# A change to a kernel

A Trainium2 kernel in Tile. Each change is traced through the code before it is run; then its result is given, and at the end why.

## The inputs

From the reference program:

~~~python
kernel_name = 'mk_adj_resnorm_d4_adj_128_860c49'
~~~

The reference program's inputs, by name, type and shape:

~~~text
x: float32 [2708, 128]
adj: float32 [2708, 2708]
L1_gnn_msg_w: float32 [128, 256]
L1_gnn_msg_b: float32 [128]
L1_gnn_upd_w: float32 [128, 256]
L1_gnn_upd_b: float32 [128]
L1_gnn_ln_w: float32 [128]
L1_gnn_ln_b: float32 [128]
L2_gnn_W: float32 [128, 128]
L2_gnn_b: float32 [128]
L2_gnn_gamma: float32 [128]
L2_gnn_beta: float32 [128]
L3_gnn_w1: float32 [4, 128, 128]
L3_gnn_w2: float32 [4, 128, 128]
L3_gnn_a: float32 [4, 128]
L3_gnn_Wlin: float32 [4, 128, 128]
L3_gnn_w: float32 [512, 128]
~~~

## The kernel

This version passes the check below. Parts that the changes do not touch are left out, as marked.

~~~python
from contextlib import ExitStack
import concourse.bass as bass
import concourse.tile as tile
from concourse import mybir
from concourse.bass import ds
from concourse.masks import make_identity
from concourse._compat import with_exitstack
FP = mybir.dt.float32
AF = mybir.ActivationFunctionType
ALU = mybir.AluOpType
AX = mybir.AxisListType
PSUM = bass.MemoryType.PSUM
P = 128
# ... lines 14 to 22 left out
I32 = mybir.dt.int32
# ... lines 24 to 26 left out
HD = HEADS * D
# ... lines 28 to 35 left out
BLOCKS3 = [
# ... lines 37 to 40 left out
KINDS = sorted({g for g, _ in BLOCKS3})
BASE3 = [4 * sum(g * j for g, j in BLOCKS3[:b]) for b in range(len(BLOCKS3))]
CHUNK3 = [4 * sum(j for _, j in BLOCKS3[:b]) for b in range(len(BLOCKS3) + 1)]
NB3 = len(BLOCKS3)
# ... lines 45 to 59 left out
def gnn_resnorm_kernel(
    ctx: ExitStack,
# ... lines 62 to 80 left out
):
# ... lines 82 to 94 left out
    def column(pool, src, name):
        t = pool.tile([P, 1], FP, name=name)
        nc.scalar.dma_start(t, src.unsqueeze(1))
# ... lines 98 to 102 left out
    def over_blocks(row):
        return row.unsqueeze(1).to_broadcast((P, NBLK, D))
    def layernorm(pool, h, dst):
# ... lines 106 to 108 left out
        nc.vector.tensor_reduce(red, h, AX.X, ALU.add)
        nc.vector.tensor_scalar(red, red, 1.0 / D, None, ALU.mult)
        nc.vector.tensor_tensor(
            h, h, red.unsqueeze(2).to_broadcast((P, NBLK, D)), ALU.subtract
        )
        nc.scalar.activation(sq, h, AF.Square)
        nc.vector.tensor_reduce(rstd, sq, AX.X, ALU.add)
# ... lines 116 to 118 left out
        nc.vector.tensor_tensor(
            dst, h, rstd.unsqueeze(2).to_broadcast((P, NBLK, D)), ALU.mult
# ... lines 121 to 162 left out
    keep = ctx.enter_context(tc.tile_pool(name="keep", bufs=1))
# ... lines 164 to 170 left out
    RW = HD + D + HEADS
    t2_dram = tables.tile([NBLK * P, RW], FP, name="t2_dram")
    ls = keep.tile([P, NBLK, LW], FP, name="ls")
    idx = keep.tile([P, NBLK, SLOTS], I32, name="idx")
    perm = keep.tile([P, NBLK], I32, name="perm")
    flag = keep.tile([P, 1], I32, name="flag")
# ... lines 177 to 180 left out
    idx3 = keep.tile([P, CHUNK3[NB3]], I32, name="idx3")
    val3 = keep.tile([P, CHUNK3[NB3]], FP, name="val3")
    rank = keep.tile([P, NBLK], I32, name="rank")
    node3 = keep.tile([P, NB3, 2], FP, name="node3")
    nc.gpsimd.memset(node3, 0.0)
    to3 = keep.tile([P, NB3], I32, name="to3")
    in32 = keep.tile([P, 1], FP, name="in32")
# ... lines 188 to 207 left out
    def rsqrt(small, n, count, v):
# ... lines 209 to 211 left out
        yi, ti = y.bitcast(I32), t.bitcast(I32)
        nc.vector.tensor_scalar(ti, v.bitcast(I32), 1, None, ALU.arith_shift_right)
        yield
        nc.vector.tensor_scalar(yi, ti, -1.0, float(0x5F3759DF), ALU.mult, ALU.add)
# ... lines 216 to 236 left out
    def deviation(small, n, count, h, sums, newton=True):
# ... lines 238 to 240 left out
        for j in range(count):
            nc.scalar.activation(
                junk[0:n], h[:, j, :], AF.Square, bias=sums[:, j : j + 1],
                accum_out=var[0:n, j : j + 1],
# ... lines 245 to 254 left out
    def normalised(small, n, count, h, sums, dst, newton=True):
# ... lines 256 to 264 left out
    graph = ExitStack()
# ... lines 266 to 268 left out
    with ExitStack() as layer:
        ring = layer.enter_context(tc.tile_pool(name="ring", bufs=RING))
        work = layer.enter_context(tc.tile_pool(name="work", bufs=1))
        small = layer.enter_context(tc.tile_pool(name="small", bufs=2))
        engine = mybir.EngineType
        hand = ExitStack()
        part = ExitStack()
        sums_ps = part.enter_context(tc.tile_pool(name="sums_ps", bufs=7, space=PSUM))
        hand.enter_context(tc.manual_schedule(engines={engine.DVE}))
# ... lines 278 to 288 left out
        places_i = work.tile([P, CAND], I32, name="places_i")
        nc.gpsimd.iota(places_i, pattern=[[-256, CAND]], base=256 * CAND, channel_multiplier=0)
        places = work.tile([P, CAND], FP, name="places")
        nc.vector.tensor_copy(places, places_i)
        node_i = work.tile([P, NBLK], I32, name="node_i")
        nc.gpsimd.iota(node_i, pattern=[[P, NBLK]], base=0, channel_multiplier=1)
# ... lines 295 to 298 left out
        for b in range(NBLK):
            nc.gpsimd.memset(caps[:, b : b + 1], float(CAPS[b]))
# ... lines 301 to 319 left out
        def clear_diagonal(part, n):
            nc.gpsimd.affine_select(
                out=part, in_=part, compare_op=ALU.not_equal, fill=0.0, base=0,
                pattern=[[-1, n]], channel_multiplier=1,
            )
        def count_and_sum(b, rows):
# ... lines 326 to 340 left out
            nc.scalar.activation(
                junk[0:n, :], rows[0:n, :], AF.Sign, accum_out=cnt[0:n, b : b + 1]
            )
        def extract(b, rows):
# ... lines 345 to 366 left out
            nc.vector.tensor_scalar(
                junk[0:n], cv[0:n], LOW, None, ALU.is_ge, ALU.add,
                accum_out=wrong[0:n, b, 1:2],
# ... lines 370 to 373 left out
            nc.vector.tensor_reduce(
                high[0:n, b : b + 1], cv[0:n].rearrange("p (s e) -> p s e", e=8)[:, :, 0],
                AX.X, ALU.max,
# ... lines 377 to 395 left out
        def ranking(g):
# ... lines 397 to 400 left out
            nc.vector.tensor_scalar(
                nkey, node[:, b0:b1], -1.0, float(b0 * P + rows - 1), ALU.mult, ALU.add
# ... lines 403 to 416 left out
            for b in range(nb):
                junk = work.tile([P, N], I8, name="junk")
                nc.scalar.activation(
                    junk[:, 0:rows], key_all, AF.Sign, bias=nkey[:, b : b + 1],
                    accum_out=above[g][:, b : b + 1],
# ... lines 422 to 428 left out
        def lists(b0, b1):
# ... lines 430 to 432 left out
            code = small.tile(shape, I32, name=f"code{nb}", tag="code", bufs=1)
            seg = small.tile(shape, I32, name=f"seg{nb}", tag="seg", bufs=1)
            low = small.tile(shape, I32, name=f"low{nb}", tag="low", bufs=1)
# ... lines 436 to 443 left out
            nc.vector.tensor_scalar(seg, seg, -1.0, float(CAND), ALU.mult, ALU.add)
            nc.vector.tensor_scalar(seg, seg, 3, None, ALU.arith_shift_right)
            nc.vector.tensor_scalar(seg, seg, float(NSEG - 1), 0.0, ALU.min, ALU.max)
            cols = rows[:, :, SLOTS + 1 : 2 * SLOTS]
            nc.vector.scalar_tensor_tensor(cols, seg, float(SEGW), low, ALU.mult, ALU.add)
            nc.vector.tensor_scalar(cols, cols, float(N - 1), 0.0, ALU.min, ALU.max)
            nc.vector.scalar_tensor_tensor(cols, v1, 0.0, cols, ALU.is_gt, ALU.mult)
            nc.vector.tensor_scalar(
                seg, seg, float(SPAN), float(127 - TOP), ALU.mult, ALU.add
# ... lines 453 to 486 left out
        def load3(b):
            k, j = BLOCKS3[b]
# ... lines 489 to 502 left out
        def spread(b, po, c0):
            g, j = BLOCKS3[b]
            c, q = P // g, 4 * j
            e = g * c
            for i, k0 in enumerate((0, SLOTS)):
                part = mine.tile([P, g, c], FP, name=f"spread{g}", tag="spread", bufs=2)
                nc.vector.tensor_tensor(
                    part,
                    lists3[:, b % 6, k0 : k0 + c].unsqueeze(1).to_broadcast((P, g, c)),
                    of_row[g].unsqueeze(2).to_broadcast((P, g, c)),
# ... lines 513 to 525 left out
            nc.vector.tensor_scalar(bad[0:n], node3[0:n, b, 0:1], float(c - 1), None, ALU.is_gt)
            nc.vector.scalar_tensor_tensor(
                bad[0:n], node3[0:n, b, 0:1], 1.0, bad[0:n], ALU.is_lt, ALU.add
            )
        kinds = small.tile([P, 32], I32, name="kinds", bufs=1)
        nc.gpsimd.iota(kinds, pattern=[[1, 32]], base=0, channel_multiplier=0)
        row_i = small.tile([P, 1], I32, name="row_i", bufs=1)
        nc.gpsimd.iota(row_i, pattern=[[1, 1]], base=0, channel_multiplier=1)
        four_i = small.tile([P, 4], I32, name="four_i", bufs=1)
        nc.gpsimd.iota(four_i, pattern=[[-32, 4]], base=0, channel_multiplier=1)
        four = small.tile([P, 4], FP, name="four", bufs=1)
        more4 = small.tile([P, 4], FP, name="more4", bufs=1)
        nc.vector.tensor_scalar(more4, four_i, 0.0, None, ALU.is_ge)
        nc.vector.scalar_tensor_tensor(four, four_i, 32.0, more4, ALU.is_lt, ALU.mult)
        nc.vector.tensor_scalar(row_i, row_i, 31, None, ALU.bitwise_and)
        nc.vector.tensor_copy(in32, row_i)
        of_row, of_chunk = {}, {}
        for g in KINDS:
            j = 32 // g
            u = small.tile([P, j, g], FP, name=f"u{g}", tag="u")
            nc.vector.tensor_scalar(
                u.rearrange("p j g -> p (j g)"), kinds[:, 0 : j * g], in32, None, ALU.is_equal
            )
            of_row[g] = keep.tile([P, g], FP, name=f"of_row{g}")
            nc.vector.tensor_reduce(of_row[g], u.rearrange("p j g -> p g j"), AX.X, ALU.add)
            w = small.tile([P, j], FP, name=f"w{g}", tag="w")
            nc.vector.tensor_reduce(w, u, AX.X, ALU.add)
            of_chunk[g] = keep.tile([P, j, 4], FP, name=f"of_chunk{g}")
            nc.vector.tensor_tensor(
                of_chunk[g], w.unsqueeze(2).to_broadcast((P, j, 4)),
                four.unsqueeze(1).to_broadcast((P, j, 4)), ALU.mult,
# ... lines 557 to 587 left out
        for b in range(SPLIT):
# ... lines 589 to 596 left out
            if b == SPLIT - 2:
                nc.vector.tensor_scalar(wrong[:, :, 4], diag, 0.0, None, ALU.is_lt)
# ... lines 599 to 611 left out
        nc.vector.tensor_scalar(zero, deg, 0.0, None, ALU.is_equal)
# ... lines 613 to 617 left out
        def layer0(b0, count, n):
# ... lines 619 to 621 left out
            for j in range(count):
# ... lines 623 to 626 left out
                nc.vector.scalar_tensor_tensor(
                    h[0:n, j, 0:f1], accs0[k][0:n, c0 : c0 + f1], deg[0:n, jb : jb + 1],
                    xs[0:n, jb, 0:f1], ALU.mult, ALU.add,
                    **({} if two else {"accum_out": sums[0:n, j : j + 1]}),
                )
                if two:
# ... lines 633 to 636 left out
                    nc.vector.tensor_reduce(sums[0:n, j : j + 1], h[0:n, j, :], AX.X, ALU.add)
            sums, v = sums[0:n, 0:count], var[0:n, 0:count]
            nc.vector.tensor_scalar(sums, sums, -1.0 / D, None, ALU.mult)
            for j in range(count):
                junk = small.tile([P, D], BF, name="ln_junk")
                nc.scalar.activation(
                    junk[0:n], h[0:n, j, :], AF.Square, bias=sums[:, j : j + 1],
                    accum_out=v[:, j : j + 1],
# ... lines 645 to 692 left out
        part.close()
        hand.close()
# ... lines 695 to 706 left out
        def messages(b, x_s, three):
# ... lines 708 to 730 left out
            for c0, c1 in chunks_of(kk):
# ... lines 732 to 739 left out
                nc.vector.tensor_tensor(
                    mk, mk, s_ps[0:n].unsqueeze(1).to_broadcast((n, kc, D)), ALU.add
# ... lines 742 to 748 left out
        def update(b, x_s, x_st, parts):
# ... lines 750 to 769 left out
            nc.vector.scalar_tensor_tensor(
                h, h, 1.0, x_s[0:n, 1, :], ALU.mult, ALU.add, accum_out=s0
# ... lines 772 to 774 left out
            nc.vector.scalar_tensor_tensor(
                h, h, rstd[0:n, 0:1], x_b[0:n], ALU.mult, ALU.add, accum_out=s1
# ... lines 777 to 785 left out
        def transposed(b, rows, cleared=False):
            r0, n = BLOCKS[b]
            junk = work.tile([P, N], I8, name="junk")
            nc.scalar.activation(
                junk[0:n, :], rows[0:n, :], AF.Relu, scale=-1.0,
                accum_out=wrong[0:n, b, 0:1],
# ... lines 792 to 821 left out
                        )
        accs2 = []
        b_row = row_on_all(keep, l2_b, "b_row")
        gamma_row = row_on_all(keep, gamma, "gamma_row")
        beta_row = row_on_all(keep, beta, "beta_row")
        def layer2(k):
            b, n = TURNS[k], BLOCKS[TURNS[k]][1]
            at = ring.tile([P, N], FP, name="at_rows", tag="rows")
            gather(at[0:n, :], at_dram, perm[0:n, b : b + 1])
            for ib in range(NBLK) if k == 0 else ORDER:
                i0, m = BLOCKS[ib]
                nc.tensor.matmul(
                    accs2[ib // 4][0:m, (ib % 4) * D : (ib % 4 + 1) * D],
                    lhsT=at[0:n, i0 : i0 + m],
                    rhs=xw[0:n, b, :],
                    start=(k == 0 and ib % 4 == 0),
                    stop=(k == NBLK - 1 and ib in (3, 7, 11, 15, 19, 20)),
                )
        def searched_again(b):
            rows, (r0, n) = load(b), BLOCKS[b]
            clear_diagonal(rows[0:n, r0 : r0 + n], n)
            return rows
        rows_of[NFULL] = searched_again(NFULL)
        again = list(range(SPLIT))
        ahead = own_row(0)
        left = list(range(SPLIT, NBLK))
        for i, b in enumerate(TURNS):
            if i == SPLIT - 2:
                sorted_lists(1)
            x_s, ahead = ahead, own_row(TURNS[i + 1]) if i + 1 < NBLK else None
            three = beside3(i)
            if i == 2 or i == SPLIT + 1:
                for b3 in beside3(i + 1):
                    load3(b3)
            for b3 in beside3(i + 2) if three or beside3(i + 1) else []:
                load3(b3)
            x_st, agg = messages(b, x_s, three)
            for _ in range(2 if i < 1 else 1):
                if left:
                    e = left.pop(0)
                    transposed(e, rows_of[e], True)
                    run(extract(e, rows_of[e]))
                    if e == SPLIT:
                        ranked(1)
                    if e == NBLK - 3:
                        run(place(SPLIT, NBLK - 2, lists(SPLIT, NBLK - 2)))
                    if e == NBLK - 1:
                        run(place(NBLK - 2, NBLK, lists(NBLK - 2, NBLK)))
            update(b, x_s, x_st, agg)
            for _ in range(2 if i in (9, 10, 11) else 1):
                if i and again:
                    e = again.pop(0)
                    transposed(e, load(e))
            if i == 11:
                accs2.extend(banks("acc2_"))
            if i >= 11:
                for k in range(2 * (i - 11), min(i, 2 * (i - 10))):
                    layer2(k)
        layer2(NBLK - 1)
        nc.vector.tensor_tensor(wrong[:, :, 1], wrong[:, :, 1], cnt, ALU.subtract)
        nc.vector.tensor_scalar(wrong[0:NREM, :, 2], high[0:NREM, :], HIGH, None, ALU.is_ge)
        nc.vector.tensor_scalar(
            wrong[:, 0:NFULL, 2], high[:, 0:NFULL], HIGH, None, ALU.is_ge
        )
        odd = work.tile([P, NBLK * 5], FP, name="odd")
        odd_sum = work.tile([P, 1], FP, name="odd_sum")
        nc.vector.tensor_scalar(
            odd, wrong.rearrange("p b k -> p (b k)"), 0.0, None, ALU.not_equal, ALU.add,
            accum_out=odd_sum,
        )
        odd3 = work.tile([P, 1], FP, name="odd3")
        nc.vector.tensor_reduce(odd3, wrong3, AX.X, ALU.add)
        nc.vector.tensor_tensor(odd_sum, odd_sum, odd3, ALU.add)
# ... lines 895 to 900 stand in the diff
        hb = work.tile([P, NBLK, D], FP, name="hb")
        x2 = work.tile([P, NBLK, D], FP, name="x2")
        nc.sync.dma_start(x2[:, 0:NFULL, :], natural(x2_dram, 0, NFULL))
        nc.sync.dma_start(x2[0:NREM, NFULL, :], x2_dram[NFULL * P : N, :])
        a_all = keep.tile([P, HEADS, D], FP, name="a_all")
        nc.scalar.dma_start(a_all, att.partition_broadcast(P))
        w1_sb = keep.tile([P, HEADS, D], FP, name="w1_s")
        nc.scalar.dma_start(w1_sb, w1.rearrange("h k o -> k h o"))
        w2_sb = work.tile([P, HEADS, D], FP, name="w2_s")
        nc.scalar.dma_start(w2_sb, w2.rearrange("h k o -> k h o"))
        w_a1 = keep.tile([P, HEADS], FP, name="w_a1")
        w_a2 = work.tile([P, HEADS], FP, name="w_a2")
        def broad(row, n, count):
            return row[0:n].unsqueeze(1).to_broadcast((n, count, D))
        ps_m = own_ps.tile([P, 512], FP, name="ps_m", tag="own")
        ps_v = tail_ps.tile([P, 512], FP, name="ps_v", tag="tail")
        for b0, count, n in quads():
            a = accs2[b0 // 4].rearrange("p (j d) -> p j d", d=D)[0:n, b0 % 4 : b0 % 4 + count]
            nc.vector.tensor_tensor(hb[0:n, b0 : b0 + count], a, broad(b_row, n, count), ALU.add)
            for b in range(b0, b0 + count):
                nc.tensor.matmul(
                    ps_m[:, 0:D], lhsT=ones[0:n, :], rhs=hb[0:n, b, :],
                    start=(b == 0), stop=(b == NBLK - 1),
                )
        for w, wa in ((w2_sb, w_a2), (w1_sb, w_a1)):
            prod = small.tile([P, HEADS, D], FP, name="w_prod")
            nc.vector.tensor_tensor(prod, w, a_all, ALU.mult)
            nc.vector.tensor_reduce(wa, prod, AX.X, ALU.add)
            nc.vector.tensor_scalar(wa, wa, 0.01, None, ALU.mult)
        mean = work.tile([P, D], FP, name="bn_mean")
        scale = work.tile([P, D], FP, name="bn_scale")
        nc.vector.tensor_scalar(mean, ps_m[:, 0:D], 1.0 / N, None, ALU.mult)
        for b0, count, n in quads():
            h = hb[0:n, b0 : b0 + count]
            sq = small.tile([P, 4, D], FP, name="bn_sq")
            nc.vector.tensor_tensor(h, h, broad(mean, n, count), ALU.subtract)
            nc.scalar.activation(sq[0:n, 0:count], h, AF.Square)
            for j in range(count):
                nc.tensor.matmul(
                    ps_v[:, 0:D], lhsT=ones[0:n, :], rhs=sq[0:n, j, :],
                    start=(b0 + j == 0), stop=(b0 + j == NBLK - 1),
                )
        sent = []
        nc.vector.tensor_scalar(scale, ps_v[:, 0:D], 1.0 / N, EPS, ALU.mult, ALU.add)
# ... lines 945 to 950 stand in the diff
            nc.vector.tensor_tensor(h, h, broad(beta_row, n, count), ALU.add)
            nc.vector.scalar_tensor_tensor(h, h, 0.2, h, ALU.mult, ALU.max)
            sums = small.tile([P, 4], FP, name="sums2")
            for j in range(count):
                nc.vector.scalar_tensor_tensor(
                    hb[0:n, b0 + j, :], hb[0:n, b0 + j, :], 1.0, x2[0:n, b0 + j, :],
                    ALU.mult, ALU.add, accum_out=sums[0:n, j : j + 1],
                )
            normalised(
                small, n, count, h, sums[0:n, 0:count], xs[0:n, b0 : b0 + count, :],
                newton=False,
            )
            w = (count - 1) * P + n
            nc.sync.dma_start(
                t2_dram[b0 * P : b0 * P + w, HD : HD + D].rearrange("(b p) w -> p b w", p=n),
                xs[0:n, b0 : b0 + count, :],
            )
            for b in range(b0, b0 + count):
                did = scatter(x3_dram, rank[0:n, b : b + 1], xs[0:n, b, :])
                for before in sent:
                    tc.declare_no_dep(
                        did, before, query=mybir.DependencyQuery.ANY_SYNC,
                        reason="each row has a place of its own",
                    )
                sent.append(did)
            pt = bank.tile([P, 512], FP, name="pt_x3", tag="bank")
            for j in range(count):
                nc.tensor.transpose(
                    pt[:, j * P : j * P + n], xs[0:n, b0 + j, :], ident[0:n, 0:n]
                )
            xt = small.tile([P, 512], FP, name="xt3")
            nc.scalar.copy(xt[:, 0:w], pt[:, 0:w])
            for j in range(count):
                at = slice(j * P, j * P + n)
                pm = bank.tile([P, 512], FP, name="pm_t", tag="bank")
                nc.tensor.matmul(pm[0:n], lhsT=xt[:, at], rhs=w2_sb, start=True, stop=True)
                pa = bank.tile([P, 512], FP, name="pa_t", tag="bank")
                nc.tensor.matmul(
                    pa[0:n, 0:HEADS], lhsT=xt[:, at], rhs=w_a2, start=True, stop=True
                )
                row = small.tile([P, HD], FP, name="t_row", bufs=4)
                nc.scalar.copy(row[0:n], pm[0:n])
                beta_t = small.tile([P, HEADS], FP, name="beta_t", bufs=4)
                nc.vector.tensor_copy(beta_t[0:n], pa[0:n, 0:HEADS])
# ... lines 995 to 1000 stand in the diff
        mine = layer.enter_context(tc.tile_pool(name="s3_mine", bufs=2))
        got = layer.enter_context(tc.tile_pool(name="s3_got", bufs=GOT))
        small = layer.enter_context(tc.tile_pool(name="s3_small", bufs=3))
        ps_z = layer.enter_context(tc.tile_pool(name="s3_ps_z", bufs=1, space=PSUM))
        ps_a = layer.enter_context(tc.tile_pool(name="s3_ps_a", bufs=1, space=PSUM))
        ps_o = layer.enter_context(tc.tile_pool(name="s3_ps_o", bufs=1, space=PSUM))
        ps_t = layer.enter_context(tc.tile_pool(name="s3_ps_t", bufs=1, space=PSUM))
        ps_m = layer.enter_context(tc.tile_pool(name="s3_ps_m", bufs=1, space=PSUM))
        layer.enter_context(
            tc.manual_schedule(engines={engine.PE, engine.DVE, engine.Activation})
        )
        wout_sb = work.tile([P, HEADS, D], FP, name="wout_s")
        nc.scalar.dma_start(wout_sb, wout.rearrange("(h k) o -> k h o", h=HEADS))
        wlin_t = []
        for hd in range(HEADS):
            raw = small.tile([P, P], FP, name="raw_wl")
            nc.scalar.dma_start(raw, wlin[hd])
            pt = ps_t.tile([P, 512], FP, name="pt_wl", tag="pt")
            nc.tensor.transpose(pt[:, 0:P], raw, ident)
            t = work.tile([P, P], FP, name=f"wlin_s{hd}")
            nc.vector.tensor_copy(t, pt[:, 0:P])
            wlin_t.append(t)
        a_99 = work.tile([P, HEADS, D], FP, name="a_99")
        nc.vector.tensor_scalar(a_99, a_all, 0.99, None, ALU.mult)
        a_ps = ps_a.tile([P, HD], FP, name="a_ps")
        nc.vector.tensor_copy(a_ps, a_99.rearrange("p h d -> p (h d)"))
        y = work.tile([P, NB3, D], FP, name="y_s")
        sums3 = work.tile([P, NB3], FP, name="sums3")
# ... lines 1029 to 1070 stand in the diff
            if w not in picks:
                picks[w] = work.tile([P, 4 * w], FP, name=f"pick{w}")
                nc.scalar.copy(
                    picks[w].rearrange("p (r w) -> p r w", r=4),
                    ident.rearrange("p (r w) -> p r w", r=4)[:, :, 0:w],
                )
            return picks[w]
        own_x = work.tile([P, 6, D], FP, name="own_x")
        nc.gpsimd.memset(own_x, 0.0)
        def own_rows(b):
            k, j = BLOCKS3[b]
            x_o = own_x[:, b % 6, :]
            for r in range(4):
                r0 = BASE3[b] + r * j * k
                nc.sync.dma_start(x_o[32 * r : 32 * r + j * k, :], x3_dram[r0 : r0 + j * k, :])
            return x_o
        own, closing, finishing, preparing, wide, sums_of = {}, [], [], [], [], {}
        few = ps_m.tile([P, 512], FP, name="few_ps")
        pds = [few[:, 32 * i : 32 * i + 32].rearrange("p (k h) -> p k h", h=HEADS) for i in (0, 1)]
        turn_ps, own_ps3, term_ps, out_ps = (
            few[:, 128:256], few[:, 64 : 64 + HEADS], few[:, 256:384], few[:, 384:512]
        )
        def wide_bank(name):
            while wide:
                yield
            wide.append(ps_t.tile([P, 512], FP, name=name, tag="pt"))
        def own_terms(b):
            g, jj = BLOCKS3[b]
            e, q = g * (P // g), 4 * jj
            x_o = own[b][0]
            nc.tensor.transpose(turn_ps, x_o, ident)
            yield
            x_ot = mine.tile([P, P], FP, name="x_ot")
            nc.scalar.copy(x_ot, turn_ps)
            yield
            yield from wide_bank("x1_ps")
            p1 = wide[0]
            nc.tensor.matmul(p1, lhsT=x_ot, rhs=w1_sb, start=True, stop=True)
            nc.tensor.matmul(own_ps3, lhsT=x_ot, rhs=w_a1, start=True, stop=True)
            yield
            x1 = mine.tile([P, HD], FP, name="x1")
            nc.scalar.copy(x1, p1)
            wide.clear()
            al = mine.tile([P, 32, HEADS], FP, name="al")
            nc.vector.tensor_tensor(
                al[:, 0:q, :],
                own_ps3.unsqueeze(1).to_broadcast((P, q, HEADS)),
                of_chunk[g].rearrange("p j r -> p (j r)")[:, 0:q].unsqueeze(2).to_broadcast(
                    (P, q, HEADS)
                ),
                ALU.mult,
            )
            yield
            nc.tensor.matmul(
                term_ps[0:e, 0 : q * HEADS], lhsT=alike[g],
                rhs=al[:, 0:q, :].rearrange("p q h -> p (q h)"), start=True, stop=True,
            )
            yield
            al_e = mine.tile([P, 32, HEADS], FP, name="al_e", bufs=4)
            nc.scalar.copy(
                al_e[0:e, 0:q, :].rearrange("p q h -> p (q h)"), term_ps[0:e, 0 : q * HEADS]
            )
            own[b] = (x_o, x1, al_e)
        def repeated(b, j, g4):
            g, _ = BLOCKS3[b]
            e = g * (P // g)
            z3 = ps_z.tile([P, 3, HD], FP, name="z3")
            z1 = ps_z.tile([P, HD], FP, name="z1")
            for r in range(4):
                rows = slice(32 * r, 32 * r + 32)
                nc.tensor.matmul(
                    z3[0:e, r, :] if r < 3 else z1[0:e],
                    lhsT=copies[g][rows, j, :], rhs=own[b][1][rows, :],
                    start=True, stop=r < 3, skip_group_check=r == 3,
                )
            nc.tensor.matmul(
                z1[0:e], lhsT=ident[0:e, 0:e], rhs=g4[0:e, 3, 0:HD],
                start=False, stop=True, skip_group_check=True,
            )
            return z3, z1
        def scores(e, r, z, a, g4, sc):
            for hd in range(HEADS):
                part_of = slice(hd * D, (hd + 1) * D)
                nc.vector.scalar_tensor_tensor(
# ... lines 1155 to 1167 stand in the diff
                        junk[0:e], g4[0:e, r, hd * D : (hd + 1) * D], AF.Identity,
                        accum_out=sc[0:e, r, hd : hd + 1],
                    )
        def rest(b, js, g4s, sc):
            g, jj = BLOCKS3[b]
            x_o, _, al = own[b]
            e, k = g * (P // g), 4 * len(js)
            s = sc[0:e, 0:k, :]
            nc.vector.tensor_tensor(s, s, al[0:e, 4 * js[0] : 4 * js[0] + k, :], ALU.add)
            for i in range(len(js)):
                s4 = sc[0:e, 4 * i : 4 * i + 4, :]
                nc.vector.tensor_tensor(s4, s4, g4s[i][0:e, :, HD + D : RW], ALU.add)
            yield
            nc.scalar.activation(s, s, AF.Tanh, scale=0.125)
            nc.scalar.activation(s, s, AF.Exp, scale=8.0)
            yield
            c0 = CHUNK3[b] + 4 * js[0]
            nc.vector.tensor_tensor(
                s, s, val3[0:e, c0 : c0 + k].unsqueeze(2).to_broadcast((e, k, HEADS)), ALU.mult
            )
            yield
            pd = pds[js[0] // 2 % 2]
            nc.tensor.matmul(
                pd[0:e, 0:k, :], lhsT=same[g][0:e, :], rhs=s, start=True, stop=True
            )
            yield
            inv = small.tile([P, 8, HEADS], FP, name="inv")
            nc.vector.reciprocal(inv[0:e, 0:k, :], pd[0:e, 0:k, :])
            nc.vector.tensor_tensor(s, s, inv[0:e, 0:k, :], ALU.mult)
            wm = small.tile([P, 8, g, HEADS], FP, name=f"wm{g}", tag="wm")
            nc.vector.tensor_tensor(
                wm[0:e, 0:k],
                mask[g][0:e].unsqueeze(1).unsqueeze(3).to_broadcast((e, k, g, HEADS)),
                s.unsqueeze(2).to_broadcast((e, k, g, HEADS)),
                ALU.mult,
            )
            yield
            if js[0] == 0:
                sums_of[b] = ps_o.tile([P, 512], FP, name="po_s")
            po = sums_of[b]
            for i, j in enumerate(js):
                for r in range(4):
                    p0 = 32 * r + j * g
                    nc.tensor.matmul(
                        po[:, p0 * HEADS : (p0 + g) * HEADS],
                        lhsT=g4s[i][0:e, r, HD : HD + D], rhs=wm[0:e, 4 * i + r, :, :],
                        start=True, stop=True,
                    )
            if js[-1] == jj - 1:
                finishing.append(finish(b, po, x_o))
        def finish(b, po, x_o):
            g, jj = BLOCKS3[b]
            w, n = jj * g, 4 * jj * g
            o_t = small.tile([P, HEADS, P], FP, name="o_ts", bufs=2)
            nc.scalar.copy(
                o_t[:, :, 0:n].rearrange("f h (r w) -> f h r w", r=4),
                po.rearrange("f (r w h) -> f h r w", r=4, h=HEADS)[:, :, :, 0:w],
            )
            yield
            yield from wide_bank("pl_s")
            pl = wide[0].rearrange("p (h i) -> p h i", h=HEADS)
            for hd in range(HEADS):
                nc.tensor.matmul(
                    pl[:, hd, 0:n], lhsT=wlin_t[hd], rhs=o_t[:, hd, 0:n], start=True, stop=True
                )
            yield
            lin = small.tile([P, HEADS, P], FP, name="lin_s", bufs=2)
            nc.scalar.activation(lin[:, :, 0:n], pl[:, :, 0:n], AF.Copy, scale=0.01)
            yield
            nc.vector.scalar_tensor_tensor(
                lin[:, :, 0:n], pl[:, :, 0:n], 1.0, lin[:, :, 0:n], ALU.mult, ALU.max
            )
            wide.clear()
            yield
            py = out_ps
            nc.tensor.matmul(
                py[0:n, 0:D],
                lhsT=chosen(w), rhs=x_o,
                start=True, stop=False,
            )
            for hd in range(HEADS):
                nc.tensor.matmul(
                    py[0:n, 0:D], lhsT=lin[:, hd, 0:n], rhs=wout_sb[:, hd, :],
                    start=False, stop=(hd == HEADS - 1),
                )
            yield
            nc.scalar.activation(
                y[0:n, b, :], py[0:n, 0:D], AF.Identity, accum_out=sums3[0:n, b : b + 1]
            )
            yield
            for b0, b1 in TOGETHER3:
                if b1 - 1 == b:
                    yield from normalised3(b0, b1)
        def normalised3(b0, b1):
            sums, v = sums3[:, b0:b1], var3[:, b0:b1]
            nc.vector.tensor_scalar(sums, sums, -1.0 / D, None, ALU.mult)
            yield
            for b in range(b0, b1):
                n = 4 * BLOCKS3[b][0] * BLOCKS3[b][1]
                junk = small.tile([P, D], FP, name="ln_junk")
                nc.scalar.activation(
                    junk[0:n], y[0:n, b, :], AF.Square, bias=sums3[0:n, b : b + 1],
                    accum_out=var3[0:n, b : b + 1],
                )
            yield
            nc.vector.tensor_scalar(v, v, 1.0 / D, EPS, ALU.mult, ALU.add)
            for _ in rsqrt(small, P, b1 - b0, v):
                pass
            yield
            for b in range(b0, b1):
                n = 4 * BLOCKS3[b][0] * BLOCKS3[b][1]
                nc.vector.tensor_scalar(
                    y[0:n, b, :], y[0:n, b, :], sums3[0:n, b : b + 1], var3[0:n, b : b + 1],
                    ALU.add, ALU.mult,
                )
                scatter(out, to3[0:n, b : b + 1], y[0:n, b, :])
        def step(early=True):
            for queue, most in ((finishing, 1), (closing, 2), (preparing, 1)):
                if queue is not preparing or early:
                    for work_of in list(queue[:most]):
                        if next(work_of, "done") == "done":
# ... lines 1289 to 1297 stand in the diff
        quads = [(b, j) for b, (_, jj) in enumerate(BLOCKS3) for j in range(jj)]
        gathered = {}
        def fetch(i):
            b, j = quads[i]
            e = BLOCKS3[b][0] * (P // BLOCKS3[b][0])
            g4 = got.tile([P, 4, RW], FP, name="g4")
            for r in range(4):
                ch = CHUNK3[b] + 4 * j + r
                gather(g4[0:e, r, :], t2_dram, idx3[0:e, ch : ch + 1])
            gathered[i] = g4
        fetch(0)
        ahead = repeated(*quads[0], gathered[0])
        for i, (b, j) in enumerate(quads):
            g, jj = BLOCKS3[b]
            e = g * (P // g)
            if j == 0:
                if b + 1 < NB3:
                    preparing.append(prepare(b + 1))
            if j % 2 == 0:
                sc, g4s = small.tile([P, 8, HEADS], FP, name="sc_s", bufs=4), []
            g4, (z3, z1) = gathered.pop(i), ahead
            g4s.append(g4)
            sc4 = sc[:, 4 * (j % 2) : 4 * (j % 2) + 4, :]
            if i + 1 < len(quads):
                fetch(i + 1)
            z = g4[0:e, 0:3, 0:HD]
            nc.vector.tensor_tensor(z, z, z3[0:e], ALU.add)
            scores(e, 3, z1, a_99.rearrange("p h d -> p (h d)"), g4, sc4[:, 3, :])
            step()
            if i + 1 < len(quads):
# ... lines 1328 to 1342 stand in the diff
        )
        nc.scalar.dma_start(x_nat[0:NREM, NFULL, 0:D], x[NFULL * P : N, :])
        with ExitStack() as layer:
            work = layer.enter_context(tc.tile_pool(name="l0", bufs=1))
            panels = layer.enter_context(tc.tile_pool(name="l0_panel", bufs=3))
            small = layer.enter_context(tc.tile_pool(name="l0_small", bufs=3))
            psum = layer.enter_context(tc.tile_pool(name="l0_ps", bufs=4, space=PSUM))
            h = work.tile([P, NBLK, D], FP, name="h0")
            nc.gpsimd.memset(h[:, NFULL, :], 0.0)
            for e0 in range(0, N, 2 * P):
                ew = min(2 * P, N - e0)
                panel = panels.tile([P, NBLK, 2 * P], FP, name="panel")
                nc.sync.dma_start(
                    panel[:, 0:NFULL, 0:ew],
                    adj[0 : NFULL * P, e0 : e0 + ew].rearrange("(b p) e -> p b e", p=P),
                )
                nc.sync.dma_start(panel[0:NREM, NFULL, 0:ew], adj[NFULL * P : N, e0 : e0 + ew])
                for o in range(0, ew, P):
                    m = min(P, ew - o)
                    eb = (e0 + o) // P
                    acc = psum.tile([P, D + 1], FP, name="acc0")
                    for b, (_, k) in enumerate(BLOCKS):
                        nc.tensor.matmul(
                            acc[0:m, :],
                            lhsT=panel[0:k, b, o : o + m],
                            rhs=x_nat[0:k, b, :],
                            start=(b == 0),
                            stop=(b == NBLK - 1),
                        )
                    deg = small.tile([P, 4], FP, name="deg")
                    nc.vector.tensor_copy(deg[0:m, 0:1], acc[0:m, D : D + 1])
                    nc.vector.tensor_scalar(
                        deg[0:m, 1:2], deg[0:m, 0:1], 0.0, None, ALU.is_equal
                    )
                    nc.vector.tensor_scalar(
                        deg[0:m, 2:3], deg[0:m, 1:2], -1.0, 1.0, ALU.mult, ALU.add
                    )
                    nc.vector.tensor_tensor(
                        deg[0:m, 3:4], deg[0:m, 0:1], deg[0:m, 1:2], ALU.add
                    )
                    nc.vector.reciprocal(deg[0:m, 3:4], deg[0:m, 3:4])
                    nc.vector.tensor_tensor(
                        deg[0:m, 3:4], deg[0:m, 3:4], deg[0:m, 2:3], ALU.mult
                    )
                    nc.vector.scalar_tensor_tensor(
                        h[0:m, eb, :],
                        acc[0:m, 0:D],
                        deg[0:m, 3:4],
                        xs[0:m, eb, :],
                        ALU.mult,
                        ALU.add,
                    )
            layernorm(work, h, xs)
        with ExitStack() as layer:
            work = layer.enter_context(tc.tile_pool(name="l1", bufs=1))
            dram = layer.enter_context(
                tc.tile_pool(name="l1_dram", bufs=1, space=bass.MemoryType.DRAM)
            )
            s_dram = dram.tile([N, D], FP, name="s_dram")
            agg = work.tile([P, NBLK, D], FP, name="agg")
            xt = None
            with ExitStack() as part:
                prep = part.enter_context(tc.tile_pool(name="l1_prep", bufs=1))
                psum = part.enter_context(tc.tile_pool(name="l1_ps0", bufs=4, space=PSUM))
                ws_t = transposed_weight(work, psum, msg_w[:, 0:D], "ws_t")
                wd_t = transposed_weight(work, psum, msg_w[:, D : 2 * D], "wd_t")
                u1_t = transposed_weight(work, psum, upd_w[:, 0:D], "u1_t")
                u2_t = transposed_weight(work, psum, upd_w[:, D : 2 * D], "u2_t")
                msgb = row_on_all(work, msg_b, "msgb")
                updb = row_on_all(work, upd_b, "updb")
                lnw = row_on_all(work, ln_w, "lnw")
                lnb = row_on_all(work, ln_b, "lnb")
                xt = transposed_x(work, psum)
                s_nat = prep.tile([P, NBLK, D], FP, name="s_nat")
# ... lines 1417 to 1433 left out
            with ExitStack() as part:
# ... lines 1435 to 1498 left out
            with ExitStack() as part:
# ... lines 1500 to 1523 left out
        with ExitStack() as layer:
# ... lines 1525 to 1532 left out
            with ExitStack() as part:
# ... lines 1534 to 1569 left out
            with ExitStack() as part:
# ... lines 1571 to 1574 left out
                nc.vector.tensor_reduce(mean, h_t, AX.X, ALU.add)
# ... lines 1576 to 1578 left out
                nc.vector.tensor_reduce(var, sq, AX.X, ALU.add)
# ... lines 1580 to 1592 left out
        with ExitStack() as layer:
# ... lines 1594 to 1605 left out
            with ExitStack() as part:
# ... lines 1607 to 1613 left out
                for hd in range(HEADS):
# ... lines 1615 to 1618 left out
                    nc.vector.tensor_scalar(
                        a_lin[:, hd, :], a_col.to_broadcast((P, 32)), 0.01, None, ALU.mult
# ... lines 1621 to 1633 left out
            with ExitStack() as part:
# ... lines 1635 to 1642 left out
                def scores(state, hd, finish_before):
                    n, quads, per = state["n"], state["quads"], state["per"]
                    x1s = state["x1s"]
                    sc = [
                        ps_s.tile([P, 512], FP, name=f"sc{c}") for c in range(len(CHUNKS))
                    ]
                    for c, (c0, cw) in enumerate(CHUNKS):
                        for q in range(quads):
                            nc.tensor.matmul(
                                sc[c][q * per : (q + 1) * per, 0:cw],
# ... lines 1653 to 1657 left out
                    for r in range(per):
# ... lines 1659 to 1674 left out
                        for c, (c0, cw) in enumerate(CHUNKS):
                            for q in range(quads):
                                nc.tensor.matmul(
                                    sc[c][q * per : (q + 1) * per, 0:cw],
# ... lines 1679 to 1684 left out
                    for c, (c0, cw) in enumerate(CHUNKS):
                        nc.scalar.activation(
                            p[0:n, c0 : c0 + cw],
                            sc[c][0:n, 0:cw],
# ... lines 1689 to 1724 left out
                        py = ps_t.tile([P, 512], FP, name="py", tag="po")
# ... lines 1726 to 1769 left out
                def attention_blocks(spans):
                    waiting = None
                    for rows, cols, n in spans:
                        state = begin(rows, cols, n)
                        for hd in range(HEADS):
                            p = scores(state, hd, waiting)
# ... lines 1776 to 1783 left out
            with ExitStack() as part:
# ... lines 1785 to 1804 left out
def kernel(**inputs):
# ... lines 1806 to 1808 left out
    from concourse import mybir as _mybir
    from concourse.bass_utils import run_bass_kernel_spmd as _run
# ... lines 1811 to 1827 left out
~~~

## The check

Each version is built for the chip and then run in the instruction-level simulator with its race detector on. The run must end, and the outputs must be finite and agree with the reference within bounds. A version can fail by a data race, a semaphore race, a deadlock, NaN or inf, wrong values, a read of memory that it has not written, or a refusal by the build. The simulator fills memory that was never written with NaN and refuses most reads of bytes that still belong to an earlier tile. Tile gives a tile its slot at its first write; tiles of one tag take their slots in the order in which the code first writes them, while other ready work may be reordered; a deadlock over slots is found when the kernel is built. The race detector takes semaphore waits and drains, with what follows from them, as order. Queue order serves between TensorE's matmuls and transposes, except in the row-tile case below; on another engine it does not order a compute instruction's write after an earlier compute instruction's read, whatever the distance. It also counts as data races, when nothing orders them, two engines on one PSUM bank and 32-partition quadrant, reads included; two matmuls from different row tiles of one tiling mode into one bank and quadrant; and two Pool instructions in which different Q7 cores both read or both write the same 16 partitions, the cores being counted from each operand's start partition. A wait on an engine's compute instruction covers its earlier compute instructions. Most reads of SBUF or PSUM bytes last written under another tensor's name are refused, padding included.

## Change 1, to the kernel above

~~~diff
--- before.py
+++ after.py
@@ -895,6 +895,8 @@
         pw = tail_ps.tile([P, 512], FP, name="pw", tag="tail")
         nc.tensor.matmul(pw[:, 0:1], lhsT=ones, rhs=odd_sum, start=True, stop=True)
         nc.vector.tensor_copy(flag, pw[:, 0:1])
+    layer3 = ExitStack()
+    ready = layer3.enter_context(tc.tile_pool(name="ready", bufs=1))
     with ExitStack() as layer:
         work = layer.enter_context(tc.tile_pool(name="bn", bufs=1))
         small = layer.enter_context(tc.tile_pool(name="bn_small", bufs=2))
@@ -945,6 +947,40 @@
         nc.scalar.activation(scale, scale, AF.Sqrt)
         nc.vector.reciprocal(scale, scale)
         nc.vector.tensor_tensor(scale, scale, gamma_row, ALU.mult)
+        jrow = ready.tile([P, 8], I32, name="jrow")
+        nc.gpsimd.iota(jrow, pattern=[[1, 8]], base=0, channel_multiplier=0)
+        copies, same, alike, mask = {}, {}, {}, {}
+        def masks(g):
+            c, js = P // g, 32 // g
+            e = g * c
+            row_of = small.tile([P, e], I32, name=f"row_of{g}", tag="row_of", bufs=2)
+            nc.gpsimd.iota(row_of, pattern=[[1, g], [0, c]], base=0, channel_multiplier=0)
+            start = small.tile([P, g], I32, name=f"start{g}", tag="start", bufs=2)
+            nc.gpsimd.iota(start, pattern=[[-c, g]], base=0, channel_multiplier=1)
+            first = small.tile([P, 8], FP, name="first", bufs=2)
+            nc.vector.tensor_scalar(first, jrow, float(-g), in32, ALU.mult, ALU.add)
+            copies[g] = ready.tile([P, js, e], FP, name=f"copies{g}")
+            for j in range(js):
+                nc.vector.tensor_scalar(
+                    copies[g][:, j, :], row_of, first[:, j : j + 1], None, ALU.is_equal
+                )
+            alike[g] = ready.tile([P, e], FP, name=f"alike{g}")
+            nc.vector.tensor_reduce(
+                alike[g], copies[g].rearrange("p j e -> p e j"), AX.X, ALU.add
+            )
+            after = small.tile([P, g], FP, name=f"after{g}", tag="after", bufs=2)
+            count = small.tile([P, 1], FP, name="count", bufs=2)
+            nc.vector.tensor_scalar(
+                after, start, 0.0, None, ALU.is_ge, ALU.add, accum_out=count
+            )
+            mask[g] = ready.tile([P, g], FP, name=f"mask{g}")
+            nc.vector.scalar_tensor_tensor(
+                mask[g], start, float(c), after, ALU.is_lt, ALU.mult
+            )
+            same[g] = ready.tile([P, e], FP, name=f"same{g}")
+            nc.vector.tensor_scalar(same[g], row_of, 1.0, count, ALU.add, ALU.is_equal)
+        for g in KINDS[:3]:
+            masks(g)
         for b0, count, n in quads():
             h = hb[0:n, b0 : b0 + count]
             nc.vector.tensor_tensor(h, h, broad(scale, n, count), ALU.mult)
@@ -995,6 +1031,8 @@
                 r0 = (b0 + j) * P
                 nc.sync.dma_start(t2_dram[r0 : r0 + n, 0:HD], row[0:n, :])
                 nc.sync.dma_start(t2_dram[r0 : r0 + n, HD + D : RW], beta_t[0:n, :])
+        for g in KINDS[3:]:
+            masks(g)
     graph.close()
     with ExitStack() as layer:
         work = layer.enter_context(tc.tile_pool(name="s3", bufs=1))
@@ -1029,42 +1067,7 @@
         nc.vector.memset(sums3, 0.0)
         var3 = work.tile([P, NB3], FP, name="var3")
         nc.vector.memset(var3, 1.0)
-        jrow = work.tile([P, 8], I32, name="jrow")
-        nc.gpsimd.iota(jrow, pattern=[[1, 8]], base=0, channel_multiplier=0)
-        copies, same, alike, mask, picks = {}, {}, {}, {}, {}
-        def masks(g):
-            c, js = P // g, 32 // g
-            e = g * c
-            row_of = small.tile([P, e], I32, name=f"row_of{g}", tag="row_of", bufs=2)
-            nc.gpsimd.iota(row_of, pattern=[[1, g], [0, c]], base=0, channel_multiplier=0)
-            start = small.tile([P, g], I32, name=f"start{g}", tag="start", bufs=2)
-            nc.gpsimd.iota(start, pattern=[[-c, g]], base=0, channel_multiplier=1)
-            first = small.tile([P, 8], FP, name="first", bufs=2)
-            nc.vector.tensor_scalar(first, jrow, float(-g), in32, ALU.mult, ALU.add)
-            yield
-            copies[g] = work.tile([P, js, e], FP, name=f"copies{g}")
-            for j in range(js):
-                if j % 2:
-                    yield
-                nc.vector.tensor_scalar(
-                    copies[g][:, j, :], row_of, first[:, j : j + 1], None, ALU.is_equal
-                )
-            yield
-            alike[g] = work.tile([P, e], FP, name=f"alike{g}")
-            nc.vector.tensor_reduce(
-                alike[g], copies[g].rearrange("p j e -> p e j"), AX.X, ALU.add
-            )
-            after = small.tile([P, g], FP, name=f"after{g}", tag="after", bufs=2)
-            count = small.tile([P, 1], FP, name="count", bufs=2)
-            nc.vector.tensor_scalar(
-                after, start, 0.0, None, ALU.is_ge, ALU.add, accum_out=count
-            )
-            mask[g] = work.tile([P, g], FP, name=f"mask{g}")
-            nc.vector.scalar_tensor_tensor(
-                mask[g], start, float(c), after, ALU.is_lt, ALU.mult
-            )
-            same[g] = work.tile([P, e], FP, name=f"same{g}")
-            nc.vector.tensor_scalar(same[g], row_of, 1.0, count, ALU.add, ALU.is_equal)
+        picks = {}
         def chosen(w):
             if w == 32:
                 return ident
@@ -1155,13 +1158,13 @@
                     g4[0:e, r, part_of], z[0:e, part_of], 0.0, a[0:e, part_of],
                     ALU.max, ALU.mult, accum_out=sc[0:e, hd : hd + 1],
                 )
-        def products(e, g4):
-            z = g4[0:e, 0:2, 0:HD]
+        def products(e, g4, count):
+            z = g4[0:e, 0:count, 0:HD]
             nc.vector.scalar_tensor_tensor(
-                z, z, 0.0, a_ps[0:e].unsqueeze(1).to_broadcast((e, 2, HD)), ALU.max, ALU.mult
-            )
-        def sums_of_products(e, g4, sc):
-            for r in range(2):
+                z, z, 0.0, a_ps[0:e].unsqueeze(1).to_broadcast((e, count, HD)), ALU.max, ALU.mult
+            )
+        def sums_of_products(e, g4, sc, count):
+            for r in range(count):
                 for hd in range(HEADS):
                     junk = small.tile([P, D], BF, name="sum_junk")
                     nc.scalar.activation(
@@ -1289,9 +1292,6 @@
                             queue.remove(work_of)
         def prepare(b):
             own[b] = (own_rows(b),)
-            if BLOCKS3[b][0] not in copies:
-                yield from masks(BLOCKS3[b][0])
-                yield
             yield from own_terms(b)
         for _ in prepare(0):
             pass
@@ -1328,15 +1328,18 @@
                 while quads[i + 1][0] not in own or len(own[quads[i + 1][0]]) < 3:
                     step()
                 ahead = repeated(*quads[i + 1], gathered[i + 1])
-            products(e, g4)
+            count = 2 if j % 2 else 3
+            products(e, g4, count)
             step()
-            sums_of_products(e, g4, sc4)
-            scores(e, 2, g4[:, 2, 0:HD], a_ps, g4, sc4[:, 2, :])
+            sums_of_products(e, g4, sc4, count)
+            if count == 2:
+                scores(e, 2, g4[:, 2, 0:HD], a_ps, g4, sc4[:, 2, :])
             step()
             if j % 2 or j == jj - 1:
                 closing.append(rest(b, list(range(j - j % 2, j + 1)), g4s, sc))
         while closing or finishing:
             step()
+    layer3.close()
     def dense_layers():
         nc.scalar.dma_start(
             x_nat[:, 0:NFULL, 0:D], x[0 : NFULL * P, :].rearrange("(b p) d -> p b d", p=P)
~~~

### Trace

1. The diff in order.
   - Hunk 1 opens `layer3` and an SBUF pool `ready` (bufs=1) ahead of the `bn` layer.
   - Hunk 2 moves `jrow` and `masks(g)` into the `bn` layer. It is now a plain function: `copies`, `alike`, `mask`, `same` come from `ready`, scratch from the current `small`. It runs for `KINDS[:3]`.
   - Hunk 3 runs it for `KINDS[3:]` before `graph.close()`.
   - Hunk 4 deletes the generator version and leaves `picks = {}`.
   - Hunk 5 gives `products` and `sums_of_products` a `count`.
   - Hunk 6 drops the mask step from `prepare`.
   - Hunk 7 sets `count` to 2 for odd `j`, otherwise 3, calls `scores` for row 2 only at 2, and closes `layer3`.

2. Does pool nesting hold? `ready` opens before `bn`, survives it, lies under `s3`, and `layer3.close()` follows the end of the `s3` block. Against those two layers it nests. The exception is `graph.close()`, which runs while `ready`, opened later, is still open. The lines that fill `graph` are left out. The tiles used across both earlier layers are `own_ps`, `tail_ps` and `bank`, which receive matmuls and so are PSUM, and the `s3` PSUM pools open right after that close. The printed lines suggest PSUM only, a different memory from `ready`. This stays a small uncertainty.

3. Which pool does `small` name inside `masks`? It is looked up at call time. Both call sites stand inside `with ExitStack() as layer` of `bn`, after `small = layer.enter_context(tc.tile_pool(name="bn_small", bufs=2))` and before `small` is rebound to `s3_small`. Scratch therefore lives in `bn_small` and is finished with inside the function. The products kept for later are in `ready`, so none of their bytes belong to a closed pool. The local `count` tile of `masks` does not touch the outer name.

4. Who writes the operands of `masks` first? `jrow` gets an iota over all 128 partitions and 8 columns. `in32` is a `keep` tile written by `nc.vector.tensor_copy(in32, row_i)` in the first layer, and `keep` stays open. `row_of` is [P, e], filled by the pattern `[[1, g], [0, c]]`, g*c = e elements. `start` is filled over g columns. `first` has 8 columns; `first[:, j : j + 1]` runs to 32//g - 1, at most 7 for g of 4 or more, and the removed version used the same width. `copies[g]` has every `j` plane written before `alike[g]` reduces it. Nothing is read unwritten.

5. Coverage: `KINDS[:3]` and `KINDS[3:]` together give every g in `BLOCKS3` once. `own_terms` reads `alike[g]`, `repeated` reads `copies[g]`, and `rest` reads `same[g]` and `mask[g]`; all were traced in code before the `s3` layer. Tile records those reads against the DVE writes and emits waits, though the pool and the layer differ.

6. Slots in `bn_small`: `row_of`, `start` and `after` share a tag across g with bufs=2, as do `first` and `count`. On the third kind, the `row_of` write needs the first kind's slot, whose last reader is `same[g]`, an earlier DVE operation depending only on `row_of` and `count`. No cycle is formed. Pool instructions around the iotas include the scatters; the iotas start at partition 0 and write different tiles, so each Q7 core writes only its own 16 partitions. The vector operations keep the removed operands: all SBUF, `first` and `count` fp32 pointer scalars. PSUM is absent.

7. Space: in `s3` the tiles move from `work` to `ready` and the mask scratch leaves, so the demand does not rise. In `bn` the growth is per kind, for g=4: 8*128*4 = 4096 bytes of `copies`, 512 each of `alike` and `same`, and a little `mask`. The other kinds are smaller. The `bn` tiles printed are about 11 KiB each for `hb` and `x2`, plus 2 KiB items. The left-out `keep` tiles prevent a total, but the earlier layer's `ring` rows are already gone.

8. `products` with count 3: `z = g4[0:e, 0:3, 0:HD]`, and `a_ps[0:e].unsqueeze(1).to_broadcast((e, 3, HD))`. The instruction has one PSUM input and one SBUF input, which the Trainium skill allows: it permits VectorE at most one tensor input from PSUM. `a_ps` is read with a zero step and stays in its one 2 KiB bank (HD = 512 fp32). Row 2 of `g4` was already completed by `nc.vector.tensor_tensor(z, z, z3[0:e], ALU.add)` over rows 0 to 2.

9. Is row 2 scored exactly once? At j=0, count is 3: ACT sums rows 0, 1, 2 into `sc[0:e, r, hd : hd + 1]`, while `scores` for row 2 is skipped; row 3 was done before. At j=1, count is 2: ACT sums rows 0 and 1, `scores` handles row 2. A last odd-length quad, j = jj-1 even, takes 3. Could the sum differ? The old `scores` accumulated max(z,0)*a_ps per head, and the new route writes that same product into `g4` and adds it through `AF.Identity` with an fp32 accumulator. Values agree up to summation order.

10. Order between DVE and ACT: the ACT reads follow `products` in code, and `rest` reads `sc` on DVE after them. `sum_junk` gets 12 writes per even quad over 3 slots, all by ACT with no readers. Manual order follows code order, and each of these waits points backwards.

11. Pacing: can losing the mask yields starve a slot? `while quads[i + 1][0] not in own or len(own[quads[i + 1][0]]) < 3: step()` still runs `own_terms` to its end, since `own[b]` has one entry until then. Fewer steps could leave `rest` and `finish` pending longer. `rest` has five yields, hence six resumptions; a pair of quads gives at least six steps and `closing` advances two, so at most two are pending in steady state, against `sc_s` bufs=4. Any later block of an already built kind took this path without mask yields before. For `GOT` and `BLOCKS3` the values are left out.

12. `x1` in `mine`, bufs=2: b+2 is prepared only once b+1 has started, and the last `repeated` of b is already in code by then. `wide_bank` waiting cannot spin: `step` advances the holder, either in `finishing` or in `preparing`.

13. Weighing: the riskiest new access is the `s3` read of `copies`, `alike`, `same` and `mask` built in another layer; it closes on `ready` being entered before `bn` and closed after `s3`. What remains is the unseen content of `graph` and the pacing against `GOT` and the single `ps_o` slot, neither with a shown failure. The forecast is a pass.

Verdict before the run: it passes the check (chance of passing: 86 in 100).

### Result

The version passed the check. It also gave the right result on a Trainium2 chip.

## Why change 1 passed

A near version read memory that it had not written, or went out of bounds:

~~~text
RuntimeError: Attempt to read data for sbuf tensor copies4_7938 (id: 1089) accessed memory that's potentially conflicting with
  - at_rows_7751 (line 829, id: 1062)
~~~

From that version to this one:

~~~diff
--- before.py
+++ after.py
@@ -962,6 +962,5 @@
             copies[g] = ready.tile([P, js, e], FP, name=f"copies{g}")
             for j in range(js):
-                if j % 2:
-                        nc.vector.tensor_scalar(
+                nc.vector.tensor_scalar(
                     copies[g][:, j, :], row_of, first[:, j : j + 1], None, ALU.is_equal
                 )
~~~

The easiest place to break is the loop over `copies[g]`. `copies[g]` is a `ready` tile with `js` planes, 8 for g = 4, and `alike[g]` reduces all of them through `copies[g].rearrange("p j e -> p e j")`. In this version `nc.vector.tensor_scalar` stands directly under `for j in range(js)`, so planes 0 to 7 are all written first.

The removed generator had `if j % 2:` guarding only a `yield`. The near version keeps that `if` with the write as its body, so planes 1, 3, 5 and 7 are written and 0, 2, 4 and 6 are not. Its message names a read of `copies4_7938` conflicting with `at_rows_7751`: the unwritten planes lie on bytes last written as `at_rows`, a tile of the earlier `ring` pool. The message does not name the reader; it is likely the `alike[g]` reduction, the first instruction that reads those planes.

The deciding rule is the check's: most reads of bytes last written under another tensor's name are refused, as the one in the message was. The differing lines supply the missing writes.

The other new access, `products` over three rows, gives VectorE one PSUM input, `a_ps`, which the Trainium skill's PSUM page allows. The chip result was also right.

The trace in hindsight. Step 4 decided it: "`copies[g]` has every `j` plane written before `alike[g]` reduces it", exactly the property the near version breaks. Recounted: 8*128*4 = 4096 bytes for g = 4; 12 `sum_junk` writes for three rows of four heads; five yields in `rest`. Step 2 guessed that `graph` holds only PSUM pools, and steps 7 and 11 rested on left-out `keep` tiles, `BLOCKS3` and `GOT`. The pass settles that closing order, space and pacing hold for these values.

To carry over. When a generator is turned into a plain function, check that removing `yield` leaves no `if` guarding the next write, and count the planes written against the planes that the following reduction reads.
